# A change to a kernel

A Trainium2 kernel in Tile for eight cores. Each change is traced through the code before it is run; then its result is given, and at the end why.

## The inputs

From the reference program:

~~~python
kernel_name = 'mk_prb_d1_jaxref_r8_c0c512'
~~~

The reference program's inputs, by name, type and shape, before any split over the cores:

~~~text
L0_attn_hidden_states: bfloat16 [2, 512, 512]
L0_attn_qkv_w: bfloat16 [12288, 512]
L0_attn_out_w: bfloat16 [512, 4096]
L0_attn_gate_w: bfloat16 [4096, 512]
L0_attn_norm_w: bfloat16 [4096]
L0_ffn_W_base: bfloat16 [512, 512]
L0_ffn_b_base: bfloat16 [512]
L0_ffn_W_router: bfloat16 [8, 512]
L0_ffn_A: bfloat16 [8, 16, 512]
L0_ffn_B: bfloat16 [8, 512, 16]
~~~

## The kernel

This version passes the check below.

~~~python
import ml_dtypes
import numpy as np
from contextlib import ExitStack
import concourse.bass as bass
from concourse import mybir
F32 = mybir.dt.float32
BF16 = mybir.dt.bfloat16
AF = mybir.ActivationFunctionType
ALU = mybir.AluOpType
GROUPS = [list(range(8))]
ALL = ("core_a", "core_b", "hbm")
PIECES = [(0, (0, 1, 2, 3)), (1, (0, 1)), (1, (2,)), (1, (3,))]
def input_shard_spec():
    return {
        "L0_attn_qkv_w": (ALL, None),
        "L0_attn_gate_w": (ALL, None),
        "L0_attn_out_w": (None, ALL),
        "L0_attn_norm_w": (ALL,),
    }
def _decay_table():
    h = np.arange(32, dtype=np.float64) + 1.0
    base = 1.0 / 2.0 ** (8.0 / 32)
    factor = 1.0 - 1 / (31 + 1e-05) + 1e-05
    slope = (base**h) * factor
    d = np.arange(512)[None, :] - np.arange(128)[:, None]
    e = np.exp(-slope[None, :, None] * np.maximum(d, 0)[:, None, :]) * (d >= 0)[:, None, :]
    e = e.reshape(128, 8, 4, 512).transpose(1, 0, 2, 3)
    return np.ascontiguousarray(e).astype(ml_dtypes.bfloat16)
def kernel(tc, ins, outs):
    nc = tc.nc
    x = ins["L0_attn_hidden_states"]
    qkv_w, gate_w = ins["L0_attn_qkv_w"], ins["L0_attn_gate_w"]
    out_w, norm_w = ins["L0_attn_out_w"], ins["L0_attn_norm_w"]
    W_base, b_base = ins["L0_ffn_W_base"], ins["L0_ffn_b_base"]
    W_router, A, B = ins["L0_ffn_W_router"], ins["L0_ffn_A"], ins["L0_ffn_B"]
    out = outs[0]
    decay_dram = nc.inline_tensor(_decay_table(), name="decay")
    rp = np.arange(128) % 16
    sel_np = np.zeros((128, 2, 32), ml_dtypes.bfloat16)
    sel_np[np.arange(128), 0, rp] = 1.0
    sel_np[np.arange(128), 1, 16 + rp] = 1.0
    sel_dram = nc.inline_tensor(sel_np.reshape(128, 64), name="selmat")
    with ExitStack() as ctx:
        cst = ctx.enter_context(tc.tile_pool(name="cst", bufs=1))
        wk = ctx.enter_context(tc.tile_pool(name="wk", bufs=2))
        ps = ctx.enter_context(
            tc.tile_pool(name="ps", bufs=2, space=bass.MemoryType.PSUM)
        )
        ctx.enter_context(tc.manual_schedule())
        BUFS = {"proj": 3, "sc": 2, "at": 2, "misc": 1}
        def psum(shape, dt, tag, name):
            return ps.tile(shape, dt, name=name, tag=tag, bufs=BUFS[tag])
        xt = [cst.tile([128, 512], BF16, name=f"xt{i}") for i in range(4)]
        xt2 = [cst.tile([128, 2, 512], BF16, name=f"xu{i}") for i in range(2)]
        wqk = [cst.tile([128, 4, 256], BF16, name=f"wqk{h}") for h in range(4)]
        wvT = cst.tile([128, 4, 4, 128], BF16, name="wvT")
        gT = cst.tile([128, 4, 512], BF16, name="gT")
        owT = cst.tile([128, 4, 512], BF16, name="owT")
        wbT = cst.tile([128, 4, 512], BF16, name="wbT")
        AT = cst.tile([128, 4, 128], BF16, name="AT")
        T = cst.tile([128, 4, 512], BF16, name="T")
        nc.sync.dma_start(out=xt[0][:], in_=x[0, 0:128, :])
        tiny = cst.tile([128, 1], F32, name="tiny")
        warm = cst.tile([128, 512], BF16, name="warm")
        nc.vector.memset(tiny[:], 0.0)
        nc.vector.memset(warm[:], 1.0)
        for j in range(1, 4):
            nc.scalar.dma_start(out=xt[j][:], in_=x[0, 128 * j : 128 * j + 128, :])
        nc.scalar.activation(tiny[:], tiny[:], AF.Silu)
        for h in range(4):
            nc.sync.dma_start_transpose(wqk[h][:], qkv_w[384 * h : 384 * h + 256, :])
        pid = nc.sync.partition_id()
        nc.sync.dma_start(
            out=T[:], in_=decay_dram[bass.ds(pid, 1)].rearrange("o p h c -> (o p) h c")
        )
        for i in range(2):
            nc.sync.dma_start(
                out=xt2[i][:],
                in_=x[1, 256 * i : 256 * i + 256, :].rearrange("(t p) c -> p t c", p=128),
            )
        for h in range(4):
            r = 384 * h + 256
            nc.sync.dma_start_transpose(wvT[:, :, h, :], qkv_w[r : r + 128, :])
        nc.sync.dma_start_transpose(gT[:], gate_w[:, :])
        xo = cst.tile([128, 512], BF16, name="xo")
        for b in range(2):
            nc.sync.dma_start(
                out=xo[64 * b : 64 * b + 64, :],
                in_=x[b].rearrange("(j s p) c -> s j p c", j=4, s=8)[
                    bass.ds(pid, 1)
                ].rearrange("s j p c -> (s j) p c"),
            )
        ident = cst.tile([128, 128], BF16, name="ident")
        nc.gpsimd.affine_select(
            out=ident[:], in_=warm[:, 0:128], pattern=[[-1, 128]],
            compare_op=ALU.is_equal, fill=0.0, base=0, channel_multiplier=1,
        )
        mhalf = cst.tile([128, 1], F32, name="mhalf")
        nc.vector.memset(mhalf[:], -0.5)
        pwm = psum([128, 512], F32, "misc", "pwarm")
        NW = 8
        for i in range(NW):
            nc.tensor.matmul(
                pwm[:], warm[:, 0:128], warm[:], start=(i == 0), stop=(i == NW - 1)
            )
        xnT = [cst.tile([128, 4, 512], BF16, name=f"xnT{b}") for b in range(2)]
        xoT = cst.tile([128, 4, 128], BF16, name="xoT")
        def ln_stats(t):
            st = wk.tile([128, 6], F32, name="st", bufs=9)
            mv = wk.tile([128, 2], F32, name="mv", bufs=9)
            ve = wk.tile([128, 1], F32, name="ve", bufs=9)
            rs = wk.tile([128, 1], F32, name="rs", bufs=9)
            nc.vector.bn_stats(st[:], t)
            nc.vector.bn_aggr(mv[:], st[:])
            nc.vector.tensor_scalar(ve[:], mv[:, 1:2], 1e-5, None, op0=ALU.add)
            nc.gpsimd.tensor_tensor(rs[:], ve[:], mhalf[:], op=ALU.pow)
            return mv, rs
        def ln_norm(t, mr):
            mv, rs = mr
            xn = wk.tile([128, 512], BF16, name="xn", bufs=9)
            nc.vector.tensor_scalar(
                xn[:], t, mv[:, 0:1], rs[:], op0=ALU.subtract, op1=ALU.mult
            )
            return xn
        def transp(xn, dest):
            pt = psum([128, 4, 128], BF16, "at", "pt")
            for k in range(4):
                nc.tensor.transpose(pt[:, k], xn[:, 128 * k : 128 * k + 128], ident[:])
            nc.scalar.copy(dest, pt[:])
        q, k_, v, s_ = {}, {}, {}, {}
        tg = [cst.tile([128, 4, 512], F32, name=f"tg{b}") for b in range(2)]
        def proj_T(b, lhs, dest, func, scale):
            p = psum([128, 512], F32, "proj", "pp")
            for k in range(4):
                nc.tensor.matmul(
                    p[:], lhs(k), xnT[b][:, k], start=(k == 0), stop=(k == 3)
                )
            nc.scalar.activation(dest, p[:], func, scale=scale)
        def proj_v(b, j):
            p = psum([128, 512], F32, "proj", "pv")
            for k in range(4):
                nc.tensor.matmul(
                    p[:], xnT[b][:, k, 128 * j : 128 * j + 128],
                    wvT[:, k].rearrange("p h c -> p (h c)"),
                    start=(k == 0), stop=(k == 3),
                )
            r = cst.tile([128, 4, 128], BF16, name=f"v{b}{j}")
            nc.scalar.activation(r[:].rearrange("p h c -> p (h c)"), p[:], AF.Silu)
            v[b, j] = r
        def proj_1(b, h, d, o):
            r = cst.tile([128, 512], BF16, name=f"qk{o}_{b}{h}")
            proj_T(b, lambda k: wqk[h][:, k, o : o + 128], r[:], AF.Silu, 1.0)
            d[b, h] = r
        def proj_qk(b, h):
            proj_1(b, h, q, 0)
            proj_1(b, h, k_, 128)
        def proj_g(b, h):
            proj_T(
                b, lambda k: gT[:, k, 128 * h : 128 * h + 128], tg[b][:, h], AF.Tanh, 0.5
            )
        def score(b, h, *tiles):
            for i in tiles:
                w = 128 * (i + 1)
                p = psum([128, w], F32, "sc", "psc")
                for j in range(i + 1):
                    nc.tensor.matmul(
                        p[:, 128 * (i - j) : 128 * (i - j) + 128],
                        k_[b, h][:, 128 * j : 128 * j + 128],
                        q[b, h][:, 128 * i : 128 * i + 128],
                        start=True, stop=True,
                    )
                s = wk.tile([128, w], BF16, name=f"s{i}", tag=f"s{i}", bufs=8)
                nc.vector.tensor_tensor(s[:], p[:], T[:, h, :w], op=ALU.mult)
                s_[b, i, h] = s
        y, sq, pa_ = {}, {}, {}
        def av(b, i):
            pa = psum([128, 4, 128], F32, "at", "pa")
            for h in range(4):
                for j in range(i + 1):
                    nc.tensor.matmul(
                        pa[:, h], v[b, j][:, h],
                        s_[b, i, h][:, 128 * (i - j) : 128 * (i - j) + 128],
                        start=(j == 0), stop=(j == i),
                    )
            y[b, i] = wk.tile([128, 4, 128], BF16, name="y", bufs=4)
            nc.vector.scalar_tensor_tensor(
                y[b, i][:], tg[b][:, :, 128 * i : 128 * i + 128], 1.0, pa[:],
                op0=ALU.add, op1=ALU.mult,
            )
            pa_[b, i] = pa
        pq_ = {}
        def square(b, i):
            sq[b, i] = wk.tile([128, 4, 128], BF16, name="sq", bufs=4)
            nc.scalar.activation(sq[b, i][:], pa_[b, i][:], AF.Square)
        def ssq(b, i):
            if i == 0:
                pq_[b] = psum([128, 4], F32, "misc", "pq")
            for h in range(4):
                nc.tensor.matmul(
                    pq_[b][:, i : i + 1], sq[b, i][:, h], warm[:, 0:1],
                    start=(h == 0), stop=(h == 3),
                )
        ow2 = cst.tile([128, 4, 512], BF16, name="ow2")
        nwf = cst.tile([128, 4], F32, name="nwf")
        def prep_ow():
            nc.vector.tensor_scalar(nwf[:], nw[:], 0.5, None, op0=ALU.mult)
            for h in range(4):
                nc.vector.tensor_scalar(
                    ow2[:, h], owT[:, h], nwf[:, h : h + 1], None, op0=ALU.mult
                )
        NE = range(len(PIECES))
        po = [cst.tile([128, len(PIECES[e][1]), 512], BF16, name=f"po{e}") for e in NE]
        rc = [cst.tile([128, len(PIECES[e][1]), 512], BF16, name=f"rc{e}") for e in NE]
        ev = [cst.tile([128, len(PIECES[e][1]), 512], BF16, name=f"ev{e}") for e in NE]
        zs = [cst.tile([128, 4, 2], BF16, name=f"zs{b}") for b in range(2)]
        zr = [cst.tile([128, 4, 2], BF16, name=f"zr{b}") for b in range(2)]
        WHERE = {(b, j): (e, i) for e, (b, js) in enumerate(PIECES) for i, j in enumerate(js)}
        def outproj(b, j, split=False):
            e, i = WHERE[b, j]
            p = psum([128, 512], F32, "proj", "po")
            for h in range(4):
                nc.tensor.matmul(
                    p[:], y[b, j][:, h], ow2[:, h], start=(h == 0), stop=(h == 3)
                )
            if split:
                nc.vector.tensor_copy(po[e][:, i, 0:256], p[:, 0:256])
                nc.scalar.copy(po[e][:, i, 256:512], p[:, 256:512])
            else:
                nc.scalar.copy(po[e][:, i, 0:512], p[:])
        base = cst.tile([128, 512], F32, name="base")
        F = {}
        def ffn_a():
            wrT = wk.tile([128, 4, 8], BF16, name="wrT")
            p = psum([128, 4, 8], BF16, "sc", "pwr")
            for k in range(4):
                nc.tensor.transpose(p[:, k], wr[:, 128 * k : 128 * k + 128], ident[:8, :8])
            nc.vector.tensor_copy(wrT[:], p[:])
            BT = cst.tile([128, 512], BF16, name="BT")
            pb = psum([128, 512], BF16, "sc", "pb")
            for ob in range(4):
                nc.tensor.transpose(
                    pb[:, 128 * ob : 128 * ob + 128],
                    bn[:, ob].rearrange("p e r -> p (e r)"), ident[:],
                )
            nc.vector.tensor_copy(BT[:], pb[:])
            F["BT"], F["wrT"] = BT, wrT
        def ffn_b():
            ph = psum([128, 136], F32, "proj", "phl")
            for k in range(4):
                nc.tensor.matmul(
                    ph[:, 128:136], xoT[:, k], F["wrT"][:, k], start=(k == 0), stop=(k == 3)
                )
            for k in range(4):
                nc.tensor.matmul(ph[:, 0:128], xoT[:, k], AT[:, k], start=(k == 0), stop=(k == 3))
            lg = wk.tile([128, 8], F32, name="lg")
            hh = wk.tile([128, 128], F32, name="hh")
            nc.vector.tensor_copy(lg[:], ph[:, 128:136])
            nc.vector.tensor_copy(hh[:], ph[:, 0:128])
            mx = wk.tile([128, 8], F32, name="mx")
            ix = wk.tile([128, 8], mybir.dt.uint32, name="ix")
            nc.vector.max(out=mx[:], in_=lg[:])
            nc.vector.max_index(out=ix[:], in_max=mx[:], in_values=lg[:])
            ixf = wk.tile([128, 2], F32, name="ixf")
            nc.vector.tensor_copy(ixf[:], ix[:, 0:2])
            df = wk.tile([128, 1], F32, name="df")
            nc.vector.tensor_tensor(df[:], mx[:, 0:1], mx[:, 1:2], op=ALU.subtract)
            th = wk.tile([128, 1], F32, name="th")
            nc.scalar.activation(th[:], df[:], AF.Tanh, scale=0.5)
            io8 = wk.tile([128, 8], F32, name="io8")
            nc.gpsimd.iota(
                io8[:], pattern=[[1, 8]], base=0, channel_multiplier=0,
                allow_small_or_imprecise_dtypes=True,
            )
            xb = wk.tile([128, 512], F32, name="xb")
            nc.gpsimd.tensor_tensor(xb[:], xo[:], bb[:], op=ALU.add)
            F.update(th=th, io8=io8, xb=xb, hh=hh, ixf=ixf)
        def ffn_c():
            w12 = wk.tile([128, 2], F32, name="w12")
            nc.vector.tensor_scalar(w12[:, 0:1], F["th"][:], 1.0, None, op0=ALU.add)
            nc.vector.tensor_scalar(
                w12[:, 1:2], F["th"][:], -1.0, 1.0, op0=ALU.mult, op1=ALU.add
            )
            cb = wk.tile([128, 2, 8], F32, name="cb")
            for i in range(2):
                nc.vector.tensor_scalar(
                    cb[:, i], F["io8"][:], F["ixf"][:, i : i + 1], w12[:, i : i + 1],
                    op0=ALU.is_equal, op1=ALU.mult,
                )
            cmb = wk.tile([128, 8], F32, name="cmb")
            nc.vector.tensor_tensor(cmb[:], cb[:, 0], cb[:, 1], op=ALU.add)
            hw = wk.tile([128, 8, 16], BF16, name="hw")
            nc.vector.tensor_tensor(
                hw[:], F["hh"][:].rearrange("p (e r) -> p e r", e=8),
                cmb[:].rearrange("p (e o) -> p e o", o=1).broadcast_to([128, 8, 16]),
                op=ALU.mult,
            )
            F["hw"] = hw
        def ffn_d():
            pw = psum([128, 128], BF16, "sc", "pw")
            nc.tensor.transpose(pw[:], F["hw"][:].rearrange("p e r -> p (e r)"), ident[:])
            hwT = wk.tile([128, 128], BF16, name="hwT")
            nc.vector.tensor_copy(hwT[:], pw[:])
            pf = psum([128, 512], F32, "proj", "pf")
            for k in range(4):
                nc.tensor.matmul(pf[:], xoT[:, k], wbT[:, k], start=(k == 0), stop=False)
            nc.tensor.matmul(pf[:], hwT[:], F["BT"][:], start=False, stop=True)
            nc.vector.tensor_tensor(base[:], pf[:], F["xb"][:], op=ALU.add)
        rr = [cst.tile([128, 1], F32, name=f"rr{b}") for b in range(2)]
        def z_send(b):
            nc.vector.tensor_copy(zs[b][:, :, 0], pq_[b][:])
            nc.vector.tensor_tensor(zs[b][:, :, 1], pq_[b][:], zs[b][:, :, 0], op=ALU.subtract)
            s = SEMS.pop(0)
            inc = cc.remote_dma_broadcast_einops(
                zr[b][:], zs[b][:], remote_sem=s,
                rearrange="R (S p) j c -> S (R p) j c", sizes={"p": 16},
            )
            cc.wait_inc(s, inc, acquire=[zr[b][:]])
        def z_finish(b):
            pz = psum([128, 1], F32, "misc", "pz")
            for g in range(2):
                o = slice(64 * b + 32 * g, 64 * b + 32 * g + 32)
                for n in range(4):
                    a, c = n // 2, n % 2
                    nc.tensor.matmul(
                        pz[o, :], sel[:, a], zr[b][:, 2 * g + a, c : c + 1],
                        start=(n == 0), stop=(n == 3),
                    )
            o = slice(64 * b, 64 * b + 64)
            ms = wk.tile([128, 1], F32, name="ms")
            nc.vector.tensor_scalar(
                ms[o, :], pz[o, :], 1.0 / 4096, 1e-5, op0=ALU.mult, op1=ALU.add
            )
            nc.gpsimd.tensor_tensor(rr[b][o, :], ms[o, :], mhalf[o, :], op=ALU.pow)
        def a2a(e):
            s = SEMS.pop(0)
            inc = cc.remote_dma_broadcast_einops(
                rc[e][:], po[e][:], remote_sem=s,
                rearrange="R (S p) j c -> S (R p) j c", sizes={"p": 16},
            )
            cc.wait_inc(s, inc, acquire=[rc[e][:]])
        def finish(e):
            b, js = PIECES[e]
            lo, hi = 64 * b + 32 * (js[0] // 2), 64 * b + 32 * (js[-1] // 2) + 32
            pr = psum([128, 512], F32, "sc", "pr")
            for g in range(2):
                o = slice(64 * b + 32 * g, 64 * b + 32 * g + 32)
                use = [j for j in js if j // 2 == g]
                for n, j in enumerate(use):
                    nc.tensor.matmul(
                        pr[o, :], sel[:, j % 2], rc[e][:, js.index(j), 0:512],
                        start=(n == 0), stop=(n == len(use) - 1),
                    )
            o = slice(lo, hi)
            res = cst.tile([128, 512], BF16, name=f"res{e}")
            nc.vector.scalar_tensor_tensor(
                res[o, :], pr[o, :], rr[b][o, 0:1], base[o, :], op0=ALU.mult, op1=ALU.add
            )
            r0 = 64 * b + 16 * js[0]
            s = SEMS.pop(0)
            inc = cc.remote_dma_broadcast_einops(
                ev[e][:], res[r0 : r0 + 16 * len(js), :], remote_sem=s,
                repeat="R (j p) c -> S (R p) j c", sizes={"p": 16},
            )
            cc.wait_inc(s, inc, acquire=[ev[e][:]])
            nc.sync.dma_start(
                out=out[b, 128 * js[0] : 128 * js[-1] + 128, :].rearrange(
                    "(j q) c -> q j c", q=128
                ),
                in_=ev[e][:],
            )
        pqk = {}
        pqk[0, 0] = psum([128, 512], F32, "proj", "pp")
        pqk[0, 128] = psum([128, 512], F32, "proj", "pp")
        pqk[1, 0] = psum([128, 512], F32, "proj", "pp")
        pqk[1, 128] = psum([128, 512], F32, "sc", "pp2")
        def qk_tile(j):
            c = slice(128 * j, 128 * j + 128)
            for (h, o), p in pqk.items():
                for k in range(4):
                    nc.tensor.matmul(
                        p[:, c], wqk[h][:, k, o : o + 128], xnT[0][:, k, c],
                        start=(k == 0), stop=(k == 3),
                    )
        mr = {}
        mr[0] = ln_stats(xt[0][:])
        mr[1] = ln_stats(xt[1][:])
        transp(ln_norm(xt[0][:], mr[0]), xnT[0][:, :, 0:128])
        mr[2] = ln_stats(xt[2][:])
        transp(ln_norm(xt[1][:], mr[1]), xnT[0][:, :, 128:256])
        qk_tile(0)
        mr[3] = ln_stats(xt[3][:])
        transp(ln_norm(xt[2][:], mr[2]), xnT[0][:, :, 256:384])
        qk_tile(1)
        transp(ln_norm(xt[3][:], mr[3]), xnT[0][:, :, 384:512])
        qk_tile(2)
        qk_tile(3)
        for (h, o), p in pqk.items():
            r = cst.tile([128, 512], BF16, name=f"qk{o}_0{h}")
            nc.scalar.activation(r[:], p[:], AF.Silu)
            (q if o == 0 else k_)[0, h] = r
        proj_1(0, 2, q, 0)
        proj_1(0, 2, k_, 128)
        score(0, 0, 3, 2)
        proj_1(0, 3, q, 0)
        score(0, 0, 1, 0)
        XB = [xt2[0][:, 0], xt2[0][:, 1], xt2[1][:, 0], xt2[1][:, 1]]
        m = {}
        def b1_norm(i):
            nc.sync.dma_start_transpose(
                xnT[1][:, :, 128 * i : 128 * i + 128], ln_norm(XB[i], m[i])[:]
            )
        m[0] = ln_stats(XB[0])
        proj_1(0, 3, k_, 128)
        score(0, 1, 3, 2)
        b1_norm(0)
        proj_v(0, 0)
        score(0, 1, 1, 0)
        m[1] = ln_stats(XB[1])
        proj_v(0, 1)
        score(0, 2, 3, 2)
        b1_norm(1)
        proj_v(0, 2)
        score(0, 2, 1, 0)
        m[2] = ln_stats(XB[2])
        proj_v(0, 3)
        score(0, 3, 3, 2)
        b1_norm(2)
        m[3] = ln_stats(XB[3])
        proj_g(0, 0)
        score(0, 3, 1, 0)
        b1_norm(3)
        nc.sync.dma_start_transpose(owT[:], out_w[:, :])
        nc.sync.dma_start_transpose(wbT[:], W_base[:, :])
        nc.sync.dma_start_transpose(AT[:], A[:, :, :].rearrange("e r d -> (e r) d"))
        mo = ln_stats(xo[:])
        sel = cst.tile([128, 2, 32], BF16, name="sel")
        nw = cst.tile([128, 4], BF16, name="nw")
        bb = cst.tile([128, 512], BF16, name="bb")
        wr = cst.tile([8, 512], BF16, name="wr")
        bn = cst.tile([128, 4, 8, 16], BF16, name="bn")
        with nc.allow_non_contiguous_dma(reason="small"):
            nc.sync.dma_start(out=nw[:], in_=norm_w[:].rearrange("(h p) -> p h", p=128))
            nc.sync.dma_start(out=sel[:], in_=sel_dram[:, :].rearrange("p (a m) -> p a m", a=2))
            nc.sync.dma_start(
                out=bb[:], in_=b_base[:].rearrange("(o c) -> o c", o=1).broadcast_to([128, 512])
            )
            nc.sync.dma_start(out=wr[:], in_=W_router[:, :])
            for ob in range(4):
                nc.sync.dma_start(
                    out=bn[:, ob],
                    in_=B[:, 128 * ob : 128 * ob + 128, :].rearrange("e p r -> p e r"),
                )
        for h in range(1, 4):
            proj_g(0, h)
        xon = ln_norm(xo[:], mo)
        proj_1(1, 0, q, 0)
        av(0, 0)
        av(0, 1)
        proj_1(1, 0, k_, 128)
        square(0, 0)
        prep_ow()
        square(0, 1)
        proj_1(1, 1, q, 0)
        ssq(0, 0)
        av(0, 2)
        score(1, 0, 3)
        outproj(0, 0)
        square(0, 2)
        score(1, 0, 2)
        av(0, 3)
        ssq(0, 1)
        proj_1(1, 1, k_, 128)
        square(0, 3)
        score(1, 0, 1, 0)
        outproj(0, 1)
        ssq(0, 2)
        outproj(0, 2)
        score(1, 1, 3)
        ssq(0, 3)
        outproj(0, 3)
        score(1, 1, 2)
        transp(xon, xoT[:])
        with tc.collective(
            replica_groups=GROUPS,
            shared_outs=[t[:] for t in rc + ev + zr],
            sems=2 + 2 * len(PIECES),
        ) as cc:
            SEMS = list(cc.sems)
            z_send(0)
            a2a(0)
            proj_1(1, 2, q, 0)
            score(1, 1, 1, 0)
            ffn_a()
            proj_1(1, 2, k_, 128)
            ffn_b()
            proj_1(1, 3, q, 0)
            score(1, 2, 3, 2)
            z_finish(0)
            proj_1(1, 3, k_, 128)
            score(1, 2, 1, 0)
            ffn_c()
            proj_g(1, 0)
            score(1, 3, 3, 2)
            ffn_d()
            proj_g(1, 1)
            score(1, 3, 1, 0)
            proj_g(1, 2)
            finish(0)
            proj_g(1, 3)
            proj_v(1, 0)
            proj_v(1, 1)
            av(1, 0)
            proj_v(1, 2)
            av(1, 1)
            square(1, 0)
            proj_v(1, 3)
            square(1, 1)
            outproj(1, 0)
            av(1, 2)
            ssq(1, 0)
            av(1, 3)
            square(1, 2)
            outproj(1, 1)
            ssq(1, 1)
            a2a(1)
            square(1, 3)
            outproj(1, 2)
            ssq(1, 2)
            ssq(1, 3)
            z_send(1)
            a2a(2)
            outproj(1, 3, split=True)
            a2a(3)
            z_finish(1)
            finish(1)
            finish(2)
            finish(3)
~~~

## The check

Each version is built for the chip and then run in the instruction-level simulator with its race detector on. The run must end, and the outputs must be finite and agree with the reference within bounds. A version can fail by a data race, a semaphore race, a deadlock, NaN or inf, wrong values, a read of memory that it has not written, or a refusal by the build. The simulator fills memory that was never written with NaN and refuses most reads of bytes that still belong to an earlier tile. Tile gives a tile its slot at its first write; tiles of one tag take their slots in the order in which the code first writes them, while other ready work may be reordered; a deadlock over slots is found when the kernel is built.

## Change 1, to the kernel above

~~~diff
--- before.py
+++ after.py
@@ -69,27 +69,51 @@
         nc.scalar.activation(tiny[:], tiny[:], AF.Silu)
         for h in range(4):
             nc.sync.dma_start_transpose(wqk[h][:], qkv_w[384 * h : 384 * h + 256, :])
+        for i in range(2):
+            nc.sync.dma_start(
+                out=xt2[i][:],
+                in_=x[1, 256 * i : 256 * i + 256, :].rearrange("(t p) c -> p t c", p=128),
+            )
         pid = nc.sync.partition_id()
         nc.sync.dma_start(
             out=T[:], in_=decay_dram[bass.ds(pid, 1)].rearrange("o p h c -> (o p) h c")
         )
-        for i in range(2):
-            nc.sync.dma_start(
-                out=xt2[i][:],
-                in_=x[1, 256 * i : 256 * i + 256, :].rearrange("(t p) c -> p t c", p=128),
-            )
         for h in range(4):
             r = 384 * h + 256
             nc.sync.dma_start_transpose(wvT[:, :, h, :], qkv_w[r : r + 128, :])
         nc.sync.dma_start_transpose(gT[:], gate_w[:, :])
         xo = cst.tile([128, 512], BF16, name="xo")
-        for b in range(2):
-            nc.sync.dma_start(
-                out=xo[64 * b : 64 * b + 64, :],
-                in_=x[b].rearrange("(j s p) c -> s j p c", j=4, s=8)[
-                    bass.ds(pid, 1)
-                ].rearrange("s j p c -> (s j) p c"),
-            )
+        sel = cst.tile([128, 2, 32], BF16, name="sel")
+        nw = cst.tile([128, 4], BF16, name="nw")
+        bb = cst.tile([128, 512], BF16, name="bb")
+        wr = cst.tile([8, 512], BF16, name="wr")
+        bn = cst.tile([128, 4, 8, 16], BF16, name="bn")
+        def late_loads():
+            nc.sync.dma_start_transpose(owT[:], out_w[:, :])
+            nc.sync.dma_start_transpose(AT[:], A[:, :, :].rearrange("e r d -> (e r) d"))
+            nc.sync.dma_start_transpose(wbT[:], W_base[:, :])
+            with nc.allow_non_contiguous_dma(reason="small"):
+                nc.sync.dma_start(out=nw[:], in_=norm_w[:].rearrange("(h p) -> p h", p=128))
+                for b in range(2):
+                    nc.sync.dma_start(
+                        out=xo[64 * b : 64 * b + 64, :],
+                        in_=x[b].rearrange("(j s p) c -> s j p c", j=4, s=8)[
+                            bass.ds(pid, 1)
+                        ].rearrange("s j p c -> (s j) p c"),
+                    )
+                nc.sync.dma_start(out=wr[:], in_=W_router[:, :])
+                for ob in range(4):
+                    nc.sync.dma_start(
+                        out=bn[:, ob],
+                        in_=B[:, 128 * ob : 128 * ob + 128, :].rearrange("e p r -> p e r"),
+                    )
+                nc.sync.dma_start(
+                    out=sel[:], in_=sel_dram[:, :].rearrange("p (a m) -> p a m", a=2)
+                )
+                nc.sync.dma_start(
+                    out=bb[:],
+                    in_=b_base[:].rearrange("(o c) -> o c", o=1).broadcast_to([128, 512]),
+                )
         ident = cst.tile([128, 128], BF16, name="ident")
         nc.gpsimd.affine_select(
             out=ident[:], in_=warm[:, 0:128], pattern=[[-1, 128]],
@@ -108,11 +132,11 @@
         def ln_stats(t):
             st = wk.tile([128, 6], F32, name="st", bufs=9)
             mv = wk.tile([128, 2], F32, name="mv", bufs=9)
+            rs = wk.tile([128, 1], F32, name="rs", bufs=9)
             ve = wk.tile([128, 1], F32, name="ve", bufs=9)
-            rs = wk.tile([128, 1], F32, name="rs", bufs=9)
             nc.vector.bn_stats(st[:], t)
             nc.vector.bn_aggr(mv[:], st[:])
-            nc.vector.tensor_scalar(ve[:], mv[:, 1:2], 1e-5, None, op0=ALU.add)
+            nc.gpsimd.tensor_scalar(ve[:], mv[:, 1:2], 1e-5, None, op0=ALU.add)
             nc.gpsimd.tensor_tensor(rs[:], ve[:], mhalf[:], op=ALU.pow)
             return mv, rs
         def ln_norm(t, mr):
@@ -173,8 +197,8 @@
                 nc.vector.tensor_tensor(s[:], p[:], T[:, h, :w], op=ALU.mult)
                 s_[b, i, h] = s
         y, sq, pa_ = {}, {}, {}
-        def av(b, i):
-            pa = psum([128, 4, 128], F32, "at", "pa")
+        def av(b, i, tag="at"):
+            pa = psum([128, 4, 128], F32, tag, "pa")
             for h in range(4):
                 for j in range(i + 1):
                     nc.tensor.matmul(
@@ -203,7 +227,7 @@
         ow2 = cst.tile([128, 4, 512], BF16, name="ow2")
         nwf = cst.tile([128, 4], F32, name="nwf")
         def prep_ow():
-            nc.vector.tensor_scalar(nwf[:], nw[:], 0.5, None, op0=ALU.mult)
+            nc.vector.tensor_scalar(nwf[:], nw[:], 32.0, None, op0=ALU.mult)
             for h in range(4):
                 nc.vector.tensor_scalar(
                     ow2[:, h], owT[:, h], nwf[:, h : h + 1], None, op0=ALU.mult
@@ -217,26 +241,34 @@
         WHERE = {(b, j): (e, i) for e, (b, js) in enumerate(PIECES) for i, j in enumerate(js)}
         def outproj(b, j, split=False):
             e, i = WHERE[b, j]
-            p = psum([128, 512], F32, "proj", "po")
-            for h in range(4):
-                nc.tensor.matmul(
-                    p[:], y[b, j][:, h], ow2[:, h], start=(h == 0), stop=(h == 3)
-                )
             if split:
-                nc.vector.tensor_copy(po[e][:, i, 0:256], p[:, 0:256])
-                nc.scalar.copy(po[e][:, i, 256:512], p[:, 256:512])
+                for c in (slice(0, 256), slice(256, 512)):
+                    p = psum([128, 256], F32, "proj", "poh")
+                    for h in range(4):
+                        nc.tensor.matmul(
+                            p[:], y[b, j][:, h], ow2[:, h, c], start=(h == 0), stop=(h == 3)
+                        )
+                    if c.start == 0:
+                        nc.scalar.copy(po[e][:, i, c], p[:])
+                    else:
+                        nc.vector.tensor_copy(po[e][:, i, c], p[:])
             else:
+                p = psum([128, 512], F32, "proj", "po")
+                for h in range(4):
+                    nc.tensor.matmul(
+                        p[:], y[b, j][:, h], ow2[:, h], start=(h == 0), stop=(h == 3)
+                    )
                 nc.scalar.copy(po[e][:, i, 0:512], p[:])
         base = cst.tile([128, 512], F32, name="base")
         F = {}
         def ffn_a():
             wrT = wk.tile([128, 4, 8], BF16, name="wrT")
-            p = psum([128, 4, 8], BF16, "sc", "pwr")
+            p = psum([128, 4, 8], BF16, "proj", "pwr")
             for k in range(4):
                 nc.tensor.transpose(p[:, k], wr[:, 128 * k : 128 * k + 128], ident[:8, :8])
             nc.vector.tensor_copy(wrT[:], p[:])
             BT = cst.tile([128, 512], BF16, name="BT")
-            pb = psum([128, 512], BF16, "sc", "pb")
+            pb = psum([128, 512], BF16, "proj", "pb")
             for ob in range(4):
                 nc.tensor.transpose(
                     pb[:, 128 * ob : 128 * ob + 128],
@@ -296,7 +328,7 @@
             )
             F["hw"] = hw
         def ffn_d():
-            pw = psum([128, 128], BF16, "sc", "pw")
+            pw = psum([128, 128], BF16, "proj", "pw")
             nc.tensor.transpose(pw[:], F["hw"][:].rearrange("p e r -> p (e r)"), ident[:])
             hwT = wk.tile([128, 128], BF16, name="hwT")
             nc.vector.tensor_copy(hwT[:], pw[:])
@@ -327,9 +359,7 @@
                     )
             o = slice(64 * b, 64 * b + 64)
             ms = wk.tile([128, 1], F32, name="ms")
-            nc.vector.tensor_scalar(
-                ms[o, :], pz[o, :], 1.0 / 4096, 1e-5, op0=ALU.mult, op1=ALU.add
-            )
+            nc.vector.tensor_scalar(ms[o, :], pz[o, :], 4096 * 1e-5, None, op0=ALU.add)
             nc.gpsimd.tensor_tensor(rr[b][o, :], ms[o, :], mhalf[o, :], op=ALU.pow)
         def a2a(e):
             s = SEMS.pop(0)
@@ -398,73 +428,47 @@
             r = cst.tile([128, 512], BF16, name=f"qk{o}_0{h}")
             nc.scalar.activation(r[:], p[:], AF.Silu)
             (q if o == 0 else k_)[0, h] = r
+        XB = [xt2[0][:, 0], xt2[0][:, 1], xt2[1][:, 0], xt2[1][:, 1]]
+        m = [ln_stats(t) for t in XB]
+        for i in range(4):
+            nc.sync.dma_start_transpose(
+                xnT[1][:, :, 128 * i : 128 * i + 128], ln_norm(XB[i], m[i])[:]
+            )
+        late_loads()
         proj_1(0, 2, q, 0)
         proj_1(0, 2, k_, 128)
         score(0, 0, 3, 2)
         proj_1(0, 3, q, 0)
         score(0, 0, 1, 0)
-        XB = [xt2[0][:, 0], xt2[0][:, 1], xt2[1][:, 0], xt2[1][:, 1]]
-        m = {}
-        def b1_norm(i):
-            nc.sync.dma_start_transpose(
-                xnT[1][:, :, 128 * i : 128 * i + 128], ln_norm(XB[i], m[i])[:]
-            )
-        m[0] = ln_stats(XB[0])
         proj_1(0, 3, k_, 128)
         score(0, 1, 3, 2)
-        b1_norm(0)
         proj_v(0, 0)
         score(0, 1, 1, 0)
-        m[1] = ln_stats(XB[1])
         proj_v(0, 1)
         score(0, 2, 3, 2)
-        b1_norm(1)
         proj_v(0, 2)
         score(0, 2, 1, 0)
-        m[2] = ln_stats(XB[2])
         proj_v(0, 3)
         score(0, 3, 3, 2)
-        b1_norm(2)
-        m[3] = ln_stats(XB[3])
         proj_g(0, 0)
         score(0, 3, 1, 0)
-        b1_norm(3)
-        nc.sync.dma_start_transpose(owT[:], out_w[:, :])
-        nc.sync.dma_start_transpose(wbT[:], W_base[:, :])
-        nc.sync.dma_start_transpose(AT[:], A[:, :, :].rearrange("e r d -> (e r) d"))
-        mo = ln_stats(xo[:])
-        sel = cst.tile([128, 2, 32], BF16, name="sel")
-        nw = cst.tile([128, 4], BF16, name="nw")
-        bb = cst.tile([128, 512], BF16, name="bb")
-        wr = cst.tile([8, 512], BF16, name="wr")
-        bn = cst.tile([128, 4, 8, 16], BF16, name="bn")
-        with nc.allow_non_contiguous_dma(reason="small"):
-            nc.sync.dma_start(out=nw[:], in_=norm_w[:].rearrange("(h p) -> p h", p=128))
-            nc.sync.dma_start(out=sel[:], in_=sel_dram[:, :].rearrange("p (a m) -> p a m", a=2))
-            nc.sync.dma_start(
-                out=bb[:], in_=b_base[:].rearrange("(o c) -> o c", o=1).broadcast_to([128, 512])
-            )
-            nc.sync.dma_start(out=wr[:], in_=W_router[:, :])
-            for ob in range(4):
-                nc.sync.dma_start(
-                    out=bn[:, ob],
-                    in_=B[:, 128 * ob : 128 * ob + 128, :].rearrange("e p r -> p e r"),
-                )
         for h in range(1, 4):
             proj_g(0, h)
-        xon = ln_norm(xo[:], mo)
+        mo = ln_stats(xo[:])
+        prep_ow()
         proj_1(1, 0, q, 0)
         av(0, 0)
         av(0, 1)
+        xon = ln_norm(xo[:], mo)
         proj_1(1, 0, k_, 128)
         square(0, 0)
-        prep_ow()
         square(0, 1)
+        outproj(0, 0)
         proj_1(1, 1, q, 0)
         ssq(0, 0)
         av(0, 2)
         score(1, 0, 3)
-        outproj(0, 0)
+        outproj(0, 1)
         square(0, 2)
         score(1, 0, 2)
         av(0, 3)
@@ -472,7 +476,6 @@
         proj_1(1, 1, k_, 128)
         square(0, 3)
         score(1, 0, 1, 0)
-        outproj(0, 1)
         ssq(0, 2)
         outproj(0, 2)
         score(1, 1, 3)
@@ -499,39 +502,35 @@
             proj_1(1, 3, k_, 128)
             score(1, 2, 1, 0)
             ffn_c()
+            proj_v(1, 0)
+            score(1, 3, 3, 2)
+            proj_v(1, 1)
+            ffn_d()
+            score(1, 3, 1, 0)
+            proj_v(1, 2)
+            proj_v(1, 3)
+            finish(0)
             proj_g(1, 0)
-            score(1, 3, 3, 2)
-            ffn_d()
             proj_g(1, 1)
-            score(1, 3, 1, 0)
             proj_g(1, 2)
-            finish(0)
             proj_g(1, 3)
-            proj_v(1, 0)
-            proj_v(1, 1)
             av(1, 0)
-            proj_v(1, 2)
             av(1, 1)
-            square(1, 0)
-            proj_v(1, 3)
-            square(1, 1)
+            av(1, 2, "sc")
+            av(1, 3, "sc")
+            for i in range(4):
+                square(1, i)
             outproj(1, 0)
-            av(1, 2)
-            ssq(1, 0)
-            av(1, 3)
-            square(1, 2)
+            for i in range(4):
+                ssq(1, i)
+            z_send(1)
             outproj(1, 1)
-            ssq(1, 1)
             a2a(1)
-            square(1, 3)
+            z_finish(1)
             outproj(1, 2)
-            ssq(1, 2)
-            ssq(1, 3)
-            z_send(1)
             a2a(2)
             outproj(1, 3, split=True)
             a2a(3)
-            z_finish(1)
             finish(1)
             finish(2)
             finish(3)
~~~

### Trace

1. The diff, in order.
 - Head loads: the `xt2` loads move above `pid` and the `T` load. The `xo` load leaves the head. `sel, nw, bb, wr, bn` are allocated early, and their loads, with `owT, AT, wbT, xo`, go into `late_loads()`.
 - `ln_stats`: `rs` and `ve` swap allocation order, and the epsilon add moves from Vector to GpSimd.
 - `av` gains a `tag` argument.
 - `prep_ow`: 0.5 becomes 32.0.
 - `outproj` split: two [128,256] PSUM tiles under "proj" instead of one tile read in halves.
 - `ffn_a` (`pwr`, `pb`) and `ffn_d` (`pw`): tag "sc" becomes "proj".
 - `z_finish`: the 1/4096 factor is dropped and the added constant is `4096 * 1e-5`.
 - Batch-1 norms: done in one block, then `late_loads()`. `prep_ow`, `xon`, `outproj(0,0)` and `outproj(0,1)` move.
 - Collective body: `proj_v(1,*)` before `proj_g(1,*)`; four `av` together, two of them under "sc"; the four squares together and the four `ssq` together; `z_send(1)` and `z_finish(1)` move earlier.

2. Names in the head. `late_loads` uses `owT, AT, wbT, nw, xo, wr, bn, sel, bb, pid`. All are bound in `kernel` before the call, and none is assigned inside the function, so each is a closure read of the same tile. The old second allocations are deleted, so no second `sel` or `bn` exists. `pid` is made once on sync, before `T`, and is used later on the same engine.

3. Who writes each late tile before its first read? `nw` and `owT`: `prep_ow`, called after `late_loads()`. `xo`: `ln_stats(xo[:])`, also after it, and both 64-partition halves are written by the b loop, so all 128 rows are covered. `wr`, `bn`: `ffn_a`. `bb`: `ffn_b`. `sel`: `z_finish(0)`. `AT`: `ffn_b`. `wbT`: `ffn_d`. Every read is later in the code than its load, and Tile derives the waits.

4. `ln_stats` on GpSimd. `nc.gpsimd.tensor_scalar(ve[:], mv[:, 1:2], 1e-5, None, op0=ALU.add)`: both operands are SBUF tiles from `wk`, so the ban on PSUM for GpSimd is not met. The next `pow` reads `ve` on the same engine. The Trainium skill warns that consecutive Pool instructions are not a barrier between Q7 cores; here each partition reads only what its own core wrote, and Tile adds waits besides. The operation is an ordinary elementwise one with an immediate; the skill lists no restriction on it, which leaves a small doubt about the builder.

5. Slots in `wk`. Calls of `ln_stats`: four for `xt`, four for `XB`, one for `xo`, which makes 9, with `bufs=9` for `st, mv, ve, rs`. `ln_norm` makes 9 `xn` tiles against 9 slots. None is reused, so taking all batch-1 norms at once holds nothing back. The `rs`/`ve` swap only changes order between separate tags.

6. The scale change. Before: rr = (S/4096 + 1e-5)^-0.5 and weights 0.5·nw. Now: rr = (S + 4096e-5)^-0.5, which is the old rr divided by 64, and the weights are 32·nw, which is the old times 64. The product is equal. The factor is a power of two, so bf16 rounding of `ow2` and `po` is unchanged in relative size. `z_send` still sends the raw sum as high part and remainder. Are both batches scaled alike? `ow2` is shared and `z_finish` serves both b. Values agree.

7. Batch-0 order. The Vector queue takes `mo`, `prep_ow`, then y(0,0), y(0,1), then `xon`. `outproj(0,0)` follows `av(0,0)` and reads y[0,0] and `ow2`, both written. "at" has two slots: pa(0,0) and pa(0,1) are released by y and `square`, and `square(0,0)`, `square(0,1)` are written before `av(0,2)`. `outproj(0,1)` before `square(0,2)` takes a "proj" slot which a Scalar copy frees; that copy waits only on earlier PE work. No later instruction is needed by an earlier one.

8. `ffn_a` and `ffn_d` under "proj", three slots. Sequence: proj_1(1,2,q), `pwr`, `pb`, proj_1(1,2,k), `phl`, … Each of `pwr`, `pb`, `pw` is read only by a Vector copy immediately following. In `ffn_d`, `pw` is freed by the `hwT` copy; `pf` takes the next slot and is freed by the `base` add. Could Vector be stuck ahead of the `pwr` copy? It has the `z_send(0)` copies and the score(1,1) products, all fed by earlier PE work. `pb` is 512 × 2 = 1024 bytes, within one bank. Transposes keep BF16 in and out. Closed.

9. Do score(1,3,3,2) and `ffn_d` cross? Vector: `ffn_c`, products for tiles 3 and 2, the `hwT` copy. PE: proj_v(1,0), scores, proj_v(1,1), the `pw` transpose. Same order on both, so no cycle.

10. `av(1,2,"sc")` and `av(1,3,"sc")`. The tile is 4 × 128 × 4 = 2048 bytes, one bank, and the total stays 3+2+2+1 = 8 banks. "sc" order: score(1,3) tiles 3,2,1,0, then `pr` of `finish(0)`, then pa(1,2), pa(1,3), then `pr` of finish 1, 2, 3. pa(1,2) needs the tile of score(1,3,0), freed by a Vector product. pa(1,3) needs `pr` of `finish(0)`, freed by the `res` operation, which needs `rr[0]`, `base` and `rc[0]`; all their producers precede it, and every core sends `a2a(0)` before it. `finish(1)` waits for `square(1,2)` and y[1,2], which are earlier. pa(1,0) and pa(1,1) fill the two "at" slots, and nothing later uses that tag.

11. Four y and sq tiles at once: `bufs=4` each. y[1,i] takes the slot of y[0,i], last read by `outproj(0,i)`; sq[1,i] takes that of sq[0,i], last read by `ssq(0,i)`. All are before the collective. The inputs `v[1,*]`, `tg[1]` and `s_[1,*,*]` are all written by then, since the `proj_g(1,3)` line precedes `av(1,0)`. The "s" tags hold 8 tiles for 2 × 4 uses.

12. "misc", one slot: `pwarm`, `pq_[0]`, pz(0), `pq_[1]`, pz(1). All `ssq(1,i)` come before `z_send(1)`, whose two Vector reads free the slot; then `z_finish(1)` writes pz. In `ssq`, `start=(h == 0)` clears only bits in the bank; the Trainium skill's PSUM page says data stay, and each column's group is closed before the next opens. The finished columns survive.

13. Semaphores. `sems=2 + 2 * len(PIECES)` = 10. Pops: z 2, a2a 4, finish 4, total 10. Each is popped once, in one order on every core. `z_finish(1)` blocks PE until all peers' `z_send(1)`, which precedes that wait on each core. `a2a(2)` and `a2a(3)` follow on all cores, and nothing before them needs them. Destinations `rc`, `ev`, `zr` are each written once.

14. Split `outproj`. Each half has matmuls of [128,128] against `ow2[:, h, c]` with 256 columns into its own tile; Scalar copies columns 0–255 and Vector 256–511. Two engines now read different banks. All 512 columns of `po[3]` are written before `a2a(3)`.

15. DMA transposes. All stay on sync, from `owT` to the four of `xnT[1]`; `late_loads` runs before the collective opens in code, and Tile serialises transposes against remote sends. No second transposing stream appears.

16. Weighing. No fault was found. The riskiest new access is pa(1,3) in a shared "sc" slot, closed by the `res` read of `pr` in `finish(0)` preceding it; next is the GpSimd `tensor_scalar`, whose operands are SBUF. The forecast is a pass.

Verdict before the run: it passes the check (chance of passing: 88 in 100).

### Result

The version passed the check.

## Why change 1 passed

A near version was refused by the build:

~~~text
ValueError: I-198: Engine Pool is invalid for TensorScalarPtr instruction. Must be DVE. A scalar_tensor_tensor runs only on the Vector engine (DVE), and the compiler refuses the program. Use nc.vector.scalar_tensor_tensor
~~~

From that version to this one:

~~~diff
--- before.py
+++ after.py
@@ -134,9 +134,9 @@
             mv = wk.tile([128, 2], F32, name="mv", bufs=9)
             rs = wk.tile([128, 1], F32, name="rs", bufs=9)
+            ve = wk.tile([128, 1], F32, name="ve", bufs=9)
             nc.vector.bn_stats(st[:], t)
             nc.vector.bn_aggr(mv[:], st[:])
-            nc.gpsimd.scalar_tensor_tensor(
-                rs[:], mv[:, 1:2], 1e-5, mhalf[:], op0=ALU.add, op1=ALU.pow
-            )
+            nc.gpsimd.tensor_scalar(ve[:], mv[:, 1:2], 1e-5, None, op0=ALU.add)
+            nc.gpsimd.tensor_tensor(rs[:], ve[:], mhalf[:], op=ALU.pow)
             return mv, rs
         def ln_norm(t, mr):
@@ -359,7 +359,7 @@
                     )
             o = slice(64 * b, 64 * b + 64)
-            nc.gpsimd.scalar_tensor_tensor(
-                rr[b][o, :], pz[o, :], 4096 * 1e-5, mhalf[o, :], op0=ALU.add, op1=ALU.pow
-            )
+            ms = wk.tile([128, 1], F32, name="ms")
+            nc.vector.tensor_scalar(ms[o, :], pz[o, :], 4096 * 1e-5, None, op0=ALU.add)
+            nc.gpsimd.tensor_tensor(rr[b][o, :], ms[o, :], mhalf[o, :], op=ALU.pow)
         def a2a(e):
             s = SEMS.pop(0)
~~~

The likeliest places to break were the two reciprocal square roots. In `ln_stats` the epsilon add moved to GpSimd as `nc.gpsimd.tensor_scalar(ve[:], mv[:, 1:2], 1e-5, None, op0=ALU.add)`. It has one tensor input and SBUF operands, and the build accepted it. In `z_finish` the PSUM read of `pz` stays on Vector, `nc.vector.tensor_scalar(ms[o, :], pz[o, :], 4096 * 1e-5, None, op0=ALU.add)`, and only SBUF tiles reach `nc.gpsimd.tensor_tensor(rr[b][o, :], ...)`.

The near version fused add and power into `nc.gpsimd.scalar_tensor_tensor`. The message's rule is that this instruction runs only on DVE: "Engine Pool is invalid for TensorScalarPtr instruction". It does not name which of the two calls was met; likely the one in `ln_stats`, called first. The second would also have read `pz` in PSUM from GpSimd, which the Trainium skill's PSUM page forbids; no run shows that refusal.

The values hold because `prep_ow` gains 64 (0.5 to 32.0) while `rr` loses 64 (the square root of 4096). The reordered tail holds because `pa(1,3)` reuses the "sc" slot of `finish(0)`'s `pr`, which the `res` operation has already read.

On a chip. No chip run of this version is shown, and a pass in the simulator leaves that open.

The trace in hindsight. The forecast was right. Steps 4, 6 and 10 carry it. Step 13 is right in "`z_finish(1)` blocks PE until all peers' `z_send(1)`", though it does not say how: `wait_inc` itself holds no engine here, and this core's later accesses to `zr[1]` wait; PE stops there because its matmuls in `z_finish(1)` read `zr[1]`. Step 15 is right in "Tile serialises transposes against remote sends": Tile orders transposes against remote-DMA sends by itself. Step 4 left "a small doubt about the builder"; the pass settles that the builder takes `tensor_scalar` on GpSimd. Step 4 weighed the engine and memory of the operands but not z_finish's PSUM read, which stays on Vector. The recounts of 9 norms, 10 semaphores and 8 banks stand.

To carry over. When arithmetic moves to GpSimd, check for each instruction form that the engine accepts it and that no operand is in PSUM; a fused add-and-power `scalar_tensor_tensor` is refused there where `tensor_scalar` followed by `tensor_tensor` builds.
